# Deeper expert-tile pipeline: eight slots instead of four, with the tile buffers laid over mixer buffers

A Trainium2 kernel in raw Bass, reviewed for correctness before it was run.

## The reference

~~~python
import numpy as np
import jax
import jax.numpy as jnp
def _softmax(x, axis=-1):
    return jax.nn.softmax(x, axis=axis)
def _gelu(x):
    return jax.nn.gelu(x, approximate=True)
def _silu(x):
    return jax.nn.silu(x)
def _sigmoid(x):
    return jax.nn.sigmoid(x)
def _layernorm(x, axis=-1, eps=1e-05):
    m = jnp.mean(x, axis=axis, keepdims=True)
    v = jnp.var(x, axis=axis, keepdims=True)
    return (x - m) / jnp.sqrt(v + eps)
def _scatter_add(tgt, idx, src, axis=0):
    return tgt.at[idx].add(src)
def _segment_sum(src, seg, n):
    return jax.ops.segment_sum(src, seg, n)
kernel_name = 'mk_prb_d2_jaxref_r8_30dc58'
def setup_inputs(seed: int=0):
    np.random.seed(seed)
    _w = jnp.asarray
    def _L0_attn_setup():
        import jax, jax.numpy as jnp
        import numpy as np
        def log_g(x):
            return jnp.where(x >= 0, jnp.log(jax.nn.relu(x) + 0.5), -jax.nn.softplus(-x))
        def parallel_scan_log(log_coeffs, log_values):
            a_star = jnp.pad(jnp.cumsum(log_coeffs, axis=1), ((0, 0), (1, 0), (0, 0)))
            log_h = a_star + jax.lax.cumlogsumexp(log_values - a_star, axis=1)
            return jnp.exp(log_h)[:, 1:]
        key = jax.random.key(seed)
        ks = jax.random.split(key, 7)
        B, T, Din, Dh = (4, 512, 128, 128)
        s = 1.0 / np.sqrt(Din)
        return {'x': jax.random.normal(ks[0], (B, T, Din), dtype=jnp.float32), 'W_f': jax.random.uniform(ks[1], (Dh, Din), jnp.float32, -s, s), 'b_f': jax.random.uniform(ks[2], (Dh,), jnp.float32, -s, s), 'W_i': jax.random.uniform(ks[3], (Dh, Din), jnp.float32, -s, s), 'b_i': jax.random.uniform(ks[4], (Dh,), jnp.float32, -s, s), 'W_h': jax.random.uniform(ks[5], (Dh, Din), jnp.float32, -s, s), 'b_h': jax.random.uniform(ks[6], (Dh,), jnp.float32, -s, s)}
    _L0_attn_in = _L0_attn_setup()
    def _L0_ffn_setup():
        import jax, jax.numpy as jnp
        import numpy as np
        FEATURES = 128
        D_IN = 128
        def fp8_gemm_optimized(x, input_scale, kernel, kernel_scale):
            s_in = input_scale[0]
            s_k = kernel_scale[0]
            x_q = (x.astype(jnp.float32) / s_in).astype(jnp.float8_e4m3fn)
            k_q = (kernel.astype(jnp.float32) / s_k).astype(jnp.float8_e4m3fn)
            y = jnp.dot(x_q.astype(jnp.float32), k_q.astype(jnp.float32), preferred_element_type=jnp.float32)
            return y * (s_in * s_k)
        key = jax.random.key(seed)
        kx, kk, kb = jax.random.split(key, 3)
        x = jax.random.normal(kx, (4, 1024, D_IN), dtype=jnp.float32)
        limit = np.sqrt(6.0 / (D_IN + FEATURES)).astype(np.float32)
        kernel = jax.random.uniform(kk, (D_IN, FEATURES), dtype=jnp.float32, minval=-limit, maxval=limit).astype(jnp.bfloat16)
        input_scale = jnp.ones((1,), dtype=jnp.float32)
        kernel_scale = jnp.ones((1,), dtype=jnp.float32)
        bias = jnp.zeros((FEATURES,), dtype=jnp.bfloat16)
        return {'x': x, 'kernel': kernel, 'input_scale': input_scale, 'kernel_scale': kernel_scale, 'bias': bias}
    _L0_ffn_in = _L0_ffn_setup()
    def _L1_attn_setup():
        import jax, jax.numpy as jnp
        import numpy as np
        import math
        D_MODEL = 128
        EXPAND = 2
        D_INNER = EXPAND * D_MODEL
        HEADDIM = 64
        NHEADS = D_INNER // HEADDIM
        D_STATE = 128
        D_CONV = 4
        CHUNK = 128
        SEQLEN = 512
        BATCH = 1
        CONV_DIM = D_INNER + 2 * (2 * D_STATE)
        D_IN_PROJ = 2 * D_INNER + 2 * (2 * D_STATE) + 2 * NHEADS
        EPS = 1e-05
        def silu(x):
            return x * jax.nn.sigmoid(x)
        def segsum_exp(a):
            T = a.shape[-1]
            m1 = jnp.tril(jnp.ones((T, T), bool), -1)
            s = jnp.cumsum(jnp.where(m1, a[..., :, None], 0.0), axis=-2)
            m0 = jnp.tril(jnp.ones((T, T), bool))
            return jnp.where(m0, jnp.exp(jnp.where(m0, s, 0.0)), 0.0)
        def ssd(x, A, B, C, chunk):
            b, L, h, p = x.shape
            c = L // chunk
            x = x.reshape(b, c, chunk, h, p)
            A = A.reshape(b, c, chunk, h).transpose(0, 3, 1, 2)
            B = B.reshape(b, c, chunk, -1)
            C = C.reshape(b, c, chunk, -1)
            A_cs = jnp.cumsum(A, axis=-1)
            Lmat = segsum_exp(A)
            Y_diag = jnp.einsum('bcln,bcsn,bhcls,bcshp->bclhp', C, B, Lmat, x)
            decay_states = jnp.exp(A_cs[..., -1:] - A_cs)
            states = jnp.einsum('bcln,bhcl,bclhp->bchpn', B, decay_states, x)
            states = jnp.concatenate([jnp.zeros_like(states[:, :1]), states], axis=1)
            decay_chunk = segsum_exp(jnp.pad(A_cs[..., -1], ((0, 0), (0, 0), (1, 0))))
            new_states = jnp.einsum('bhzc,bchpn->bzhpn', decay_chunk, states)
            states, final_state = (new_states[:, :-1], new_states[:, -1])
            Y_off = jnp.einsum('bcln,bchpn,bhcl->bclhp', C, states, jnp.exp(A_cs))
            Y = (Y_diag + Y_off).reshape(b, L, h, p)
            return (Y, final_state)
        key = jax.random.key(seed)
        ks = jax.random.split(key, 8)
        s = 0.02
        u = jax.random.normal(ks[0], (BATCH, SEQLEN, D_MODEL), jnp.float32)
        in_proj_w = jax.random.normal(ks[1], (D_IN_PROJ, D_MODEL), jnp.float32) * s
        conv_w = jax.random.normal(ks[2], (CONV_DIM, 1, D_CONV), jnp.float32) * (1.0 / math.sqrt(D_CONV))
        conv_b = jnp.zeros((CONV_DIM,), jnp.float32)
        dt = jnp.exp(jax.random.uniform(ks[3], (NHEADS,)) * (math.log(0.1) - math.log(0.001)) + math.log(0.001))
        dt = jnp.clip(dt, 0.0001)
        dt_bias = dt + jnp.log(-jnp.expm1(-dt))
        A_log = jnp.log(jax.random.uniform(ks[4], (NHEADS,), minval=1.0, maxval=16.0))
        D = jnp.ones((NHEADS,), jnp.float32)
        fc_D_w = jax.random.normal(ks[5], (NHEADS, D_INNER), jnp.float32) * s
        norm_w = jnp.ones((D_INNER,), jnp.float32)
        out_proj_w = jax.random.normal(ks[6], (D_MODEL, D_INNER), jnp.float32) * s
        return dict(u=u, in_proj_w=in_proj_w, conv_w=conv_w, conv_b=conv_b, dt_bias=dt_bias, A_log=A_log, D=D, fc_D_w=fc_D_w, norm_w=norm_w, out_proj_w=out_proj_w)
    _L1_attn_in = _L1_attn_setup()
    def _L1_ffn_setup():
        import jax, jax.numpy as jnp
        import numpy as np
        E = 8
        TOP_K = 2
        D = 128
        F = 256
        B, S = (2, 256)
        key = jax.random.key(seed)
        k0, k1, k2, k3, k4 = jax.random.split(key, 5)
        return {'hidden_states': jax.random.normal(k0, (B, S, D), dtype=jnp.float32), 'gate_w': jax.random.normal(k1, (D, E), dtype=jnp.float32) * 0.02, 'w1': jax.random.normal(k2, (E, D, F), dtype=jnp.float32) * 0.02, 'w2': jax.random.normal(k3, (E, F, D), dtype=jnp.float32) * 0.02, 'w3': jax.random.normal(k4, (E, D, F), dtype=jnp.float32) * 0.02}
    _L1_ffn_in = _L1_ffn_setup()
    _d = {'L0_attn_x': _L0_attn_in['x'], 'L0_attn_W_f': _L0_attn_in['W_f'], 'L0_attn_b_f': _L0_attn_in['b_f'], 'L0_attn_W_i': _L0_attn_in['W_i'], 'L0_attn_b_i': _L0_attn_in['b_i'], 'L0_attn_W_h': _L0_attn_in['W_h'], 'L0_attn_b_h': _L0_attn_in['b_h'], 'L0_ffn_kernel': _L0_ffn_in['kernel'], 'L0_ffn_input_scale': _L0_ffn_in['input_scale'], 'L0_ffn_kernel_scale': _L0_ffn_in['kernel_scale'], 'L0_ffn_bias': _L0_ffn_in['bias'], 'L1_attn_in_proj_w': _L1_attn_in['in_proj_w'], 'L1_attn_conv_w': _L1_attn_in['conv_w'], 'L1_attn_conv_b': _L1_attn_in['conv_b'], 'L1_attn_dt_bias': _L1_attn_in['dt_bias'], 'L1_attn_A_log': _L1_attn_in['A_log'], 'L1_attn_D': _L1_attn_in['D'], 'L1_attn_fc_D_w': _L1_attn_in['fc_D_w'], 'L1_attn_norm_w': _L1_attn_in['norm_w'], 'L1_attn_out_proj_w': _L1_attn_in['out_proj_w'], 'L1_ffn_gate_w': _L1_ffn_in['gate_w'], 'L1_ffn_w1': _L1_ffn_in['w1'], 'L1_ffn_w2': _L1_ffn_in['w2'], 'L1_ffn_w3': _L1_ffn_in['w3']}
    _x0 = _d['L0_attn_x']
    _d['L0_attn_x'] = jax.random.normal(jax.random.fold_in(jax.random.key(seed), 1), (8, 512, 128), dtype=_x0.dtype)
    del _x0
    return _d
def reference(L0_attn_x, L0_attn_W_f, L0_attn_b_f, L0_attn_W_i, L0_attn_b_i, L0_attn_W_h, L0_attn_b_h, L0_ffn_kernel, L0_ffn_input_scale, L0_ffn_kernel_scale, L0_ffn_bias, L1_attn_in_proj_w, L1_attn_conv_w, L1_attn_conv_b, L1_attn_dt_bias, L1_attn_A_log, L1_attn_D, L1_attn_fc_D_w, L1_attn_norm_w, L1_attn_out_proj_w, L1_ffn_gate_w, L1_ffn_w1, L1_ffn_w2, L1_ffn_w3):
    def _L0_attn_ref(x, W_f, b_f, W_i, b_i, W_h, b_h):
        import jax, jax.numpy as jnp
        import numpy as np
        def log_g(x):
            return jnp.where(x >= 0, jnp.log(jax.nn.relu(x) + 0.5), -jax.nn.softplus(-x))
        def parallel_scan_log(log_coeffs, log_values):
            a_star = jnp.pad(jnp.cumsum(log_coeffs, axis=1), ((0, 0), (1, 0), (0, 0)))
            log_h = a_star + jax.lax.cumlogsumexp(log_values - a_star, axis=1)
            return jnp.exp(log_h)[:, 1:]
        B = x.shape[0]
        Dh = W_f.shape[0]
        f_pre = jnp.einsum('btd,hd->bth', x, W_f) + b_f
        i_pre = jnp.einsum('btd,hd->bth', x, W_i) + b_i
        h_pre = jnp.einsum('btd,hd->bth', x, W_h) + b_h
        diff = jax.nn.softplus(-f_pre) - jax.nn.softplus(-i_pre)
        log_f = -jax.nn.softplus(diff)
        log_i = -jax.nn.softplus(-diff)
        log_h0 = jnp.zeros((B, 1, Dh), dtype=x.dtype)
        log_tilde_h = log_g(h_pre)
        log_values = jnp.concatenate([log_h0, log_i + log_tilde_h], axis=1)
        return parallel_scan_log(log_f, log_values)
    def _L0_ffn_ref(x, kernel, input_scale, kernel_scale, bias):
        import jax, jax.numpy as jnp
        import numpy as np
        FEATURES = 128
        D_IN = 128
        def fp8_gemm_optimized(x, input_scale, kernel, kernel_scale):
            s_in = input_scale[0]
            s_k = kernel_scale[0]
            x_q = (x.astype(jnp.float32) / s_in).astype(jnp.float8_e4m3fn)
            k_q = (kernel.astype(jnp.float32) / s_k).astype(jnp.float8_e4m3fn)
            y = jnp.dot(x_q.astype(jnp.float32), k_q.astype(jnp.float32), preferred_element_type=jnp.float32)
            return y * (s_in * s_k)
        dtype = jnp.bfloat16
        x = x.astype(dtype)
        orig_shape = x.shape
        x2 = x.reshape(-1, x.shape[-1])
        y = fp8_gemm_optimized(x2, input_scale, kernel, kernel_scale)
        y = y.astype(dtype) + bias
        return y.reshape(orig_shape[:-1] + (FEATURES,))
    def _L1_attn_ref(u, in_proj_w, conv_w, conv_b, dt_bias, A_log, D, fc_D_w, norm_w, out_proj_w):
        import jax, jax.numpy as jnp
        import numpy as np
        import math
        D_MODEL = 128
        EXPAND = 2
        D_INNER = EXPAND * D_MODEL
        HEADDIM = 64
        NHEADS = D_INNER // HEADDIM
        D_STATE = 128
        D_CONV = 4
        CHUNK = 128
        SEQLEN = 512
        BATCH = 1
        CONV_DIM = D_INNER + 2 * (2 * D_STATE)
        D_IN_PROJ = 2 * D_INNER + 2 * (2 * D_STATE) + 2 * NHEADS
        EPS = 1e-05
        def silu(x):
            return x * jax.nn.sigmoid(x)
        def segsum_exp(a):
            T = a.shape[-1]
            m1 = jnp.tril(jnp.ones((T, T), bool), -1)
            s = jnp.cumsum(jnp.where(m1, a[..., :, None], 0.0), axis=-2)
            m0 = jnp.tril(jnp.ones((T, T), bool))
            return jnp.where(m0, jnp.exp(jnp.where(m0, s, 0.0)), 0.0)
        def ssd(x, A, B, C, chunk):
            b, L, h, p = x.shape
            c = L // chunk
            x = x.reshape(b, c, chunk, h, p)
            A = A.reshape(b, c, chunk, h).transpose(0, 3, 1, 2)
            B = B.reshape(b, c, chunk, -1)
            C = C.reshape(b, c, chunk, -1)
            A_cs = jnp.cumsum(A, axis=-1)
            Lmat = segsum_exp(A)
            Y_diag = jnp.einsum('bcln,bcsn,bhcls,bcshp->bclhp', C, B, Lmat, x)
            decay_states = jnp.exp(A_cs[..., -1:] - A_cs)
            states = jnp.einsum('bcln,bhcl,bclhp->bchpn', B, decay_states, x)
            states = jnp.concatenate([jnp.zeros_like(states[:, :1]), states], axis=1)
            decay_chunk = segsum_exp(jnp.pad(A_cs[..., -1], ((0, 0), (0, 0), (1, 0))))
            new_states = jnp.einsum('bhzc,bchpn->bzhpn', decay_chunk, states)
            states, final_state = (new_states[:, :-1], new_states[:, -1])
            Y_off = jnp.einsum('bcln,bchpn,bhcl->bclhp', C, states, jnp.exp(A_cs))
            Y = (Y_diag + Y_off).reshape(b, L, h, p)
            return (Y, final_state)
        b, l, _ = u.shape
        zxbcdt = u @ in_proj_w.T
        z = zxbcdt[..., :D_INNER]
        xBC = zxbcdt[..., D_INNER:D_INNER + CONV_DIM]
        dt = zxbcdt[..., D_INNER + CONV_DIM:]
        dt = jnp.concatenate([dt[..., :NHEADS], jnp.flip(dt[..., NHEADS:], axis=1)], axis=0)
        dt = jax.nn.softplus(dt + dt_bias)
        xc = jnp.transpose(xBC, (0, 2, 1))
        xc = jax.lax.conv_general_dilated(xc, conv_w, (1,), [(D_CONV - 1, 0)], feature_group_count=CONV_DIM, dimension_numbers=('NCH', 'OIH', 'NCH'))
        xc = xc + conv_b[None, :, None]
        xBC = silu(jnp.transpose(xc, (0, 2, 1)))
        x = xBC[..., :D_INNER]
        BC = xBC[..., D_INNER:]
        x_og = x
        x2 = jnp.concatenate([x, jnp.flip(x, 1)], axis=0)
        BC = jnp.concatenate([BC[..., :2 * D_STATE], jnp.flip(BC[..., 2 * D_STATE:], 1)], axis=0)
        B = BC[..., :D_STATE]
        C = BC[..., D_STATE:]
        xh = x2.reshape(2 * b, l, NHEADS, HEADDIM)
        A = -jnp.exp(A_log)
        Y, final_state = ssd(xh * dt[..., None], A * dt, B, C, CHUNK)
        y = Y + xh * D[:, None]
        y = y.reshape(2 * b, l, D_INNER)
        y = jnp.concatenate([jnp.zeros_like(y[:, :1]), y[:, :-1]], axis=1)
        y_fw, y_bw = (y[:b], jnp.flip(y[b:], 1))
        fd = x_og @ fc_D_w.T + D
        y = y_fw + y_bw + x_og * jnp.repeat(fd, HEADDIM, axis=-1)
        yg = y * silu(z)
        yn = yg * jax.lax.rsqrt(jnp.mean(yg * yg, axis=-1, keepdims=True) + EPS) * norm_w
        return yn @ out_proj_w.T
    def _L1_ffn_ref(hidden_states, gate_w, w1, w2, w3):
        import jax, jax.numpy as jnp
        import numpy as np
        E = 8
        TOP_K = 2
        D = 128
        F = 256
        B, S = (2, 256)
        b, s, d = hidden_states.shape
        x = hidden_states.reshape(-1, d)
        router_logits = x @ gate_w
        probs = jax.nn.softmax(router_logits, axis=-1)
        top_w, top_i = jax.lax.top_k(probs, TOP_K)
        top_w = top_w / jnp.sum(top_w, axis=-1, keepdims=True)
        out = jnp.zeros_like(x)
        for e in range(E):
            w_e = jnp.sum(jnp.where(top_i == e, top_w, 0.0), axis=-1)
            act = jax.nn.silu(x @ w1[e]) * (x @ w3[e])
            out = out + act @ w2[e] * w_e[:, None]
        return out.reshape(b, s, d)
    x = L0_attn_x
    xn = _layernorm(x, axis=-1)
    x = x + _L0_attn_ref(xn, L0_attn_W_f, L0_attn_b_f, L0_attn_W_i, L0_attn_b_i, L0_attn_W_h, L0_attn_b_h) + _L0_ffn_ref(xn, L0_ffn_kernel, L0_ffn_input_scale, L0_ffn_kernel_scale, L0_ffn_bias)
    xn = _layernorm(x, axis=-1)
    x = x + _L1_attn_ref(xn, L1_attn_in_proj_w, L1_attn_conv_w, L1_attn_conv_b, L1_attn_dt_bias, L1_attn_A_log, L1_attn_D, L1_attn_fc_D_w, L1_attn_norm_w, L1_attn_out_proj_w) + _L1_ffn_ref(xn, L1_ffn_gate_w, L1_ffn_w1, L1_ffn_w2, L1_ffn_w3)
    return x
_drawn_inputs = setup_inputs
def setup_inputs(seed=0):
    import zlib
    import numpy as np
    out = dict(_drawn_inputs(seed))
    spreads = {'L0_ffn_bias': (0.0, 0.1),
     'L1_attn_conv_b': (0.0, 0.1),
     'L1_attn_D': (1.0, 0.6),
     'L1_attn_norm_w': (1.0, 0.6)}
    factors = {'L0_attn_b_f': 8.0,
     'L0_attn_b_i': 8.0,
     'L1_attn_dt_bias': 64.0,
     'L1_attn_A_log': 8.0,
     'L1_attn_fc_D_w': 45.499,
     'L1_ffn_gate_w': 8.0,
     'L1_ffn_w1': 8.0,
     'L1_ffn_w2': 8.0,
     'L1_ffn_w3': 8.0}
    for name, (base, spread) in spreads.items():
        noise = np.random.default_rng([zlib.crc32(name.encode()), seed]).standard_normal(out[name].shape)
        drawn = base * np.exp(spread * noise) if base else spread * noise
        out[name] = jnp.asarray(drawn.astype(out[name].dtype))
    for name, factor in factors.items():
        out[name] = (out[name] * factor).astype(out[name].dtype)
    return out
~~~

## The kernel before

This version passed the check below.

Parts that the change does not touch are left out, as marked.

~~~python
from contextlib import ExitStack
import numpy as np
import concourse.bass as bass
from concourse import mybir
P = 128
B, S, D = 8, 512, 128
NT = S // P
TILES = B * NT
HEADS, HDIM = 4, 64
INNER = HEADS * HDIM
CT = INNER // P
CONV = INNER + 4 * P
TAPS = 4
E, F = 8, 256
TOP = 2
SLOT_TILES = (B * S * TOP + E * (P - 1)) // P + 1
EPS = 1e-5
CLAMP = 40.0
FP8_MIN = 2.0 ** -6
FP8_MAGIC = 1.5 * 2.0 ** 20
STEPS = 2 * NT
PAY = D + 4
DEEP = 4
F32, F32R = mybir.dt.float32, mybir.dt.float32r
BF16, U32, I32 = mybir.dt.bfloat16, mybir.dt.uint32, mybir.dt.int32
ALU, ACT, AX = mybir.AluOpType, mybir.ActivationFunctionType, mybir.AxisListType
XA, XB, BF_, CF_, BB_, CB_ = range(6)
CONV_ORDER = [XA, XB, BF_, BB_, CF_, CB_]
IDENT, AFTER, BEFORE, UPTO, FROM, ONES = range(6)
def shape_constants():
    k = np.arange(P)[:, None]
    j = np.arange(P)[None, :]
    return np.stack([k == j, k > j, k < j, k <= j, k >= j, k + j >= 0], 1).astype(np.float32)
ROUTE_GAP, ROUTE_BOTH, ROUTE_ALL = 14, 15, 43
EX_LAST = (SLOT_TILES - 1) // DEEP * DEEP
def unit(u):
    d, k = u % 2, u // 2
    return d, (k if d == 0 else NT - 1 - k), k
def build(nc, x, w_gates, b_gates, w_fp8, s_in, s_w, b_fp8, w_inT, conv_w, conv_b, dt_bias, a_log, d_skip,
          w_fd, norm_w, w_outT, gate_w, w13, w2, consts, iotas, row_ids, spare_ids, slots_d, pairs_d, rows_d, out):
    with ExitStack() as ctx:
        def sb(name, shape, dt=F32):
            return ctx.enter_context(nc.sbuf_tensor(name, shape, dt))
        def sem(name):
            return ctx.enter_context(nc.semaphore(name))
        bank = [ctx.enter_context(nc.psum_tensor(f"bank{i}", [P, 512], F32)) for i in range(8)]
        conv_ps = bank[0:2]
        seg_ps = bank[2]
        gram_ps = bank[3]
        y_ps = bank[4]
        state_ps = bank[5]
        tm_ps = [bank[5], bank[2], bank[3], bank[4]]
        l0a_ps, l0b_ps = bank[6], bank[7]
        x_all = sb("x_all", [P, TILES, D])
        logits = sb("logits", [P, TILES, E])
        cst = sb("cst", [P, 6, P])
        ident, ones = cst[:, IDENT, :], cst[:, ONES, :]
        wg = sb("wg", [P, 3, P])
        bg = sb("bg", [P, 3])
        kq = sb("kq", [P, P], BF16)
        kraw = sb("kraw", [P, P], BF16)
        b8 = sb("b8", [P, 1], BF16)
        scales = sb("scales", [P, 2])
        iscale = sb("iscale", [P, 2])
        sprod = sb("sprod", [P, 1])
# ... lines 66 to 105 left out
        xs = sb("xs", [P, CT, S + 2])
        bc = sb("bc", [P, 4, S])
        zs = sb("zs", [P, CT, S])
        xtm = sb("xtm", [P, NT, INNER])
        btm = sb("btm", [P, 2, NT, P])
# ... lines 111 to 117 left out
        seg = sb("seg", [P, 2, HEADS, P])
        dec = sb("dec", [P, 2, HEADS, P])
        mm_ = sb("mm_", [P, 2, HEADS, P])
        xdd = sb("xdd", [P, 2, INNER])
        state = sb("state", [P, 2, INNER])
        stt_ = sb("stt_", [P, INNER])
        yo = sb("yo", [P, INNER])
        yt = sb("yt", [P, 2, INNER])
        nb = sb("nb", [P, CT, S])
        skip = sb("skip", [P, CT, S])
        yg = sb("yg", [P, CT, S])
        ms = sb("ms", [P, NT])
        rms = sb("rms", [P, NT])
        ws1 = sb("ws1", [P, E, 2 * F])
        ws2 = sb("ws2", [P, E, CT, D])
        taps = ws1[:].rearrange("p e f -> p (e f)")[:, 0:TAPS * CONV].rearrange("p (k n) -> p k n", k=TAPS)
        iota = sb("iota", [P, SLOT_TILES])
        rev = sb("rev", [P, E])
        taken = [0]
        def reuse(n):
            taken[0] += n
            return work[:, taken[0] - n:taken[0]]
        def te(x):
            return x.rearrange("p (t e) -> p t e", e=E)
        stage = reuse(2 * TOP * NT * PAY).rearrange("p (q k t w) -> p q k t w", q=2, k=TOP, t=NT)
        oh, score, both, pos = (te(reuse(TILES * E)) for _ in range(4))
        picks = [te(reuse(TILES * E)) for _ in range(TOP)]
        totals, running = (reuse(TILES * E).rearrange("p (e t) -> p e t", e=E) for _ in range(2))
        begun = te(reuse(SLOT_TILES * E))
        best = sb("best", [P, TOP, TILES])
        low = sb("low", [P, TILES])
        weight = sb("weight", [P, TOP, TILES])
        count_i = sb("count_i", [P, E], I32)
        need = sb("need", [P, E])
        upto_e = sb("upto_e", [P, E])
        base = sb("base", [P, E])
        posf = sb("posf", [P, TOP, TILES])
        slot = sb("slot", [P, TOP, TILES], U32)
        tile_ef = sb("tile_ef", [P, SLOT_TILES])
        tile_e = sb("tile_e", [P, SLOT_TILES], I32)
        ids = sb("ids", [P, TOP, TILES, 1], I32)
        spare = sb("spare", [P, PAY])
        xe = sb("xe", [P, DEEP, PAY])
        xeT = sb("xeT", [P, 2, P])
        to_row = sb("to_row", [P, DEEP, 1], U32)
        sg = seg[:].rearrange("p a h l -> p (a h l)")[:, 0:2 * F].rearrange("p (q f) -> p q f", q=2)
        hid = dec[:].rearrange("p a h l -> p (a h l)")[:, 0:2 * F].rearrange("p (q f) -> p q f", q=2)
        hidT = mm_[:].rearrange("p a h l -> p (a h l)")[:, 0:2 * F].rearrange("p (q f) -> p q f", q=2)
        ye = yt[:].rearrange("p a (c d) -> p (a c) d", d=D)
        pair = xdt[:].rearrange("p d c (a w) -> p (d c a) w", w=D).rearrange("p (q t k) w -> p q t k w", q=2, k=TOP)
        ld_x0, ld_x, ld_a, ld_b, out_st = sem("ld_x0"), sem("ld_x"), sem("ld_a"), sem("ld_b"), sem("out_st")
        prep_v, prep_p, prep_s, prep_m, uh_r, ul_r = (
            sem(n) for n in ("prep_v", "prep_p", "prep_s", "prep_m", "uh_r", "ul_r"))
        bst, bag, var_e, rs = sem("bst"), sem("bag"), sem("var_e"), sem("rs")
        xn_r, tr1, xnT_r, pre_mm, pre_r = sem("xn_r"), sem("tr1"), sem("xnT_r"), sem("pre_mm"), sem("pre_r")
        cl_r, ex_r, ln_r, sp_r, df_r = sem("cl_r"), sem("ex_r"), sem("ln_r"), sem("sp_r"), sem("df_r")
        lh_r, cd_r, ed_r, ld_r, spd_r, li_r, gt_r = (sem(n) for n in ("lh_r", "cd_r", "ed_r", "ld_r", "spd_r", "li_r", "gt_r"))
        g_r, v_r, h_r = sem("g_r"), sem("v_r"), sem("h_r")
        q_v, q_p, ffn_mm, y_r, yb_r, hs_r = (sem(n) for n in ("q_v", "q_p", "ffn_mm", "y_r", "yb_r", "hs_r"))
        trh, x1_r, xn2_r, tr2, uT_r, lg_mm, lg_r = (sem(n) for n in ("trh", "x1_r", "xn2_r", "tr2", "uT_r", "lg_mm", "lg_r"))
        dt_mm, dt_v, dt_s, ea_mm, ea_r = (sem(n) for n in ("dt_mm", "dt_v", "dt_s", "ea_mm", "ea_r"))
        cv_mm, cv_r, tm_mm, tm_r, g_mm, gm_r, fd_mm, sk_r, nb_r, xdt_r = (
            sem(n) for n in ("cv_mm", "cv_r", "tm_mm", "tm_r", "g_mm", "gm_r", "fd_mm", "sk_r", "nb_r", "xdt_r"))
        seg_r, seg_mm, dec_r, m_r, xdd_r, yd_mm, st_mm, stp_r, st_r, yo_r, yt_r, sh_mm = (
            sem(n) for n in ("seg_r", "seg_mm", "dec_r", "m_r", "xdd_r", "yd_mm", "st_mm", "stp_r", "st_r", "yo_r", "yt_r", "sh_mm"))
        nbs_r, ya_r, yg_r, sq_r, ms_mm, ms_r, rms_r, pj_mm, acc_r = (
            sem(n) for n in ("nbs_r", "ya_r", "yg_r", "sq_r", "ms_mm", "ms_r", "rms_r", "pj_mm", "acc_r"))
        ld_w, ld_t, slots_zero, rows_st, ids_in = (
            sem(n) for n in ("ld_w", "ld_t", "slots_zero", "rows_st", "ids_in"))
        ld_stage, scattered, pair_in = ([sem(f"{n}{q}") for q in range(2)] for n in ("ld_stage", "scattered", "pair_in"))
        xe_in, y_out = ([sem(f"{n}{q}") for q in range(DEEP)] for n in ("xe_in", "y_out"))
        route, gap_exp, rank_mm = sem("route"), sem("gap_exp"), sem("rank_mm")
        xeT_mm, xeT_r, row_r, h_mm, sg_r, hid_r, hidT_mm, hidT_r, y_mm, ye_r = (
            sem(n) for n in ("xeT_mm", "xeT_r", "row_r", "h_mm", "sg_r", "hid_r", "hidT_mm", "hidT_r", "y_mm",
                             "ye_r"))
        carried = sem("carried")
        sum1, sum2, spare_r = sem("sum1"), sem("sum2"), sem("spare_r")
        per_batch = {1: [dt_mm, pj_mm, ea_mm, ea_r, ms_mm, ms_r, rms_r],
                     2: [dt_s, g_mm, gm_r, fd_mm, sk_r, nb_r, xdt_r, nbs_r, ya_r, yg_r, sq_r],
                     4: [tm_mm, tm_r, stp_r, acc_r],
                     5: [dt_v],
                     6: [xdd_r, st_mm, st_r, yo_r],
                     8: [cv_mm, cv_r, seg_r, seg_mm, dec_r, m_r, yd_mm, yt_r, sh_mm]}
        block = ctx.enter_context(nc.Block())
        loads_a = [(cst[:], consts), (wg[:], w_gates), (bg[:], b_gates), (kraw[:], w_fp8), (b8[:], b_fp8),
                   (scales[:, 0:1], s_in.partition_broadcast(P)), (scales[:, 1:2], s_w.partition_broadcast(P))]
        loads_b = [(w_in[:], w_inT), (taps, conv_w.partition_broadcast(P)), (cb[:], conv_b),
                   (dtb[:, 0:HEADS], dt_bias.partition_broadcast(P)), (dtb[:, HEADS:], dt_bias.partition_broadcast(P)),
                   (a_neg[:, 0:HEADS], a_log.partition_broadcast(P)), (a_neg[:, HEADS:], a_log.partition_broadcast(P)),
                   (dcol[:], d_skip), (wfd[:], w_fd), (nw[:], norm_w), (wout[:], w_outT), (gate[:], gate_w)]
        @block.sync
        def _(sp):
            def store(b):
                sp.wait_ge(sum2, NT * (b + 1))
                sp.dma_start(out[b].rearrange("(t p) d -> p t d", p=P),
                             x_all[:, NT * b:NT * b + NT, :]).then_inc(out_st, 16)
            def load_x(b, done):
                sp.dma_start(x_all[:, NT * b:NT * b + NT, :], x[b].rearrange("(t p) d -> p t d", p=P)).then_inc(done, 16)
            load_x(0, ld_x0)
            for dst, src in loads_a:
                sp.dma_start(dst, src).then_inc(ld_a, 16)
            for dst, src in loads_b:
                sp.dma_start(dst, src).then_inc(ld_b, 16)
            for b in range(1, B):
                load_x(b, ld_x)
            sp.wait_ge(prep_m, 5)
            sp.dma_start(ws1[:], w13).then_inc(ld_w, 16)
            sp.dma_start(ws2[:], w2).then_inc(ld_w, 16)
            sp.wait_ge(spare_r, 1)
            sp.dma_start(spare[:, D:D + 1].bitcast(I32), spare_ids).then_inc(ld_t, 16)
            sp.dma_start(ids[:, :, :, 0], row_ids).then_inc(ld_t, 16)
            sp.dma_start(iota[:], iotas).then_inc(ld_t, 16)
            sp.wait_ge(ld_t, 48)
            sp.dma_start(slots_d.rearrange("(t p) w -> p t w", p=P),
                         spare[:].unsqueeze(1).to_broadcast([P, SLOT_TILES, PAY])).then_inc(slots_zero, 16)
            with sp.Fori(0, B) as b:
                sp.wait_ge(xn2_r, 4 * b + 4)
                sp.dma_start(rows_d[bass.ds(b * NT, NT), :, :].rearrange("t p d -> p t d"), xn[:]).then_inc(rows_st, 16)
            sp.wait_ge(rows_st, 16 * B)
            for b in range(B):
                if b >= 2:
                    sp.wait_ge(scattered[b % 2], 16 * NT * TOP * (b // 2))
                for k in range(TOP):
                    sp.dma_start(stage[:, b % 2, k, :, 0:D],
                                 rows_d[b * NT:(b + 1) * NT].rearrange("t p d -> p t d")).then_inc(ld_stage[b % 2], 16)
            for one in scattered:
                sp.wait_ge(one, 16 * NT * TOP * B // 2)
            slot_tiles = slots_d.rearrange("(t p) w -> t p w", p=P)
            def load_tile(i, n, free):
                if free:
                    sp.wait_ge(xeT_mm, i - DEEP + 1)
                    sp.wait_ge(row_r, i - DEEP + 1)
                sp.dma_start(xe[:, n, :], slot_tiles[bass.ds(i, 1)].rearrange("a p w -> p (a w)")).then_inc(xe_in[n], 16)
            for n in range(DEEP):
                load_tile(n, n, False)
            with sp.Fori(1, SLOT_TILES // DEEP) as group:
                for n in range(DEEP):
                    load_tile(group * DEEP + n, n, True)
            for one in y_out:
                sp.wait_ge(one, 16 * SLOT_TILES // DEEP)
            by_token = pairs_d[0:B * S * TOP].rearrange("(g t p k) d -> g p t k d", p=P, k=TOP, t=NT)
            for b in range(B):
                if b >= 2:
                    sp.wait_ge(sum2, NT * (b - 1))
                sp.dma_start(pair[:, b % 2], by_token[b]).then_inc(pair_in[b % 2], 16)
                if b >= 1:
                    store(b - 1)
            store(B - 1)
            sp.wait_ge(out_st, 16 * B)
        @block.tensor
        def _(pe):
            def l0_transpose(b):
                pe.wait_ge(xn_r, 4 * b + 4)
                if not (isinstance(b, int) and b == 0):
                    pe.wait_ge(uh_r, b)
                for j in range(NT):
                    mm = nc.tensor.transpose(l0a_ps[:, j * P:(j + 1) * P], xn[:, j, :], ident)
                mm.then_inc(tr1, 1)
            def l0_gates(b, g):
                pe.wait_ge(xnT_r, b + 1)
                ps = (l0b_ps, l0a_ps, l0b_ps)[g]
                if g == 0 and not (isinstance(b, int) and b == 0):
                    pe.wait_ge(lg_r, b)
                if g == 2:
                    pe.wait_ge(pre_r, 3 * b + 1)
                nc.tensor.matmul(ps[:], wg[:, g, :], xnT[:], start=True, stop=True).then_inc(pre_mm, 1)
            def l0_ffn(b):
                pe.wait_ge(pre_r, 3 * b + 2)
                pe.wait_ge(q_p, 2 * b + 2)
                nc.tensor.matmul(l0a_ps[:], kq[:], xq[:], start=True, stop=True).then_inc(ffn_mm, 1)
            def l0_back(b):
                pe.wait_ge(pre_r, 3 * b + 3)
                pe.wait_ge(hs_r, b + 1)
                for j in range(NT):
                    mm = nc.tensor.transpose(l0b_ps[:, j * P:(j + 1) * P], hT[:, j * P:(j + 1) * P], ident)
                mm.then_inc(trh, 1)
            def l0_u(b):
                pe.wait_ge(y_r, b + 1)
                pe.wait_ge(xn2_r, 4 * b + 4)
                for j in range(NT):
                    mm = nc.tensor.transpose(l0a_ps[:, j * P:(j + 1) * P], xn[:, j, :], ident)
                mm.then_inc(tr2, 1)
# ... lines 300 to 315 left out
            def mx_conv(b, n):
# ... lines 317 to 331 left out
                for part, (w, u) in enumerate(((hi, uT_hi), (lo, uT_hi), (hi, uT_lo))):
                    if part == 2 and n == 0:
                        pe.wait_ge(ul_r, b)
                    for k, one in enumerate(w):
                        mm = nc.tensor.matmul(ps[:], one, u[:, first + k:first + k + S],
                                              start=(part == 0 and k == 0), stop=(part == 2 and k == len(w) - 1))
                mm.then_inc(cv_mm, 1)
            def mx_timemajor(b, n):
                pe.wait_ge(cv_r, 8 * b + 4)
                pe.wait_ge(*((ms_r, b), (acc_r, 4 * b), (sk_r, 2 * b + 1), (sk_r, 2 * b + 2))[n])
                for q in range(4):
# ... lines 343 to 345 left out
                    else:
                        src = bc[:, 2 * (n - 2), q * P:(q + 1) * P]
                    mm = nc.tensor.transpose(tm_ps[n][:, q * P:(q + 1) * P], src, ident)
                mm.then_inc(tm_mm, 1)
            def mx_gram(b, d):
# ... lines 351 to 353 left out
                for c in range(NT):
                    mm = nc.tensor.matmul(ps[:, c * P:(c + 1) * P], bc[:, 2 * d, c * P:(c + 1) * P],
                                          bc[:, 2 * d + 1, c * P:(c + 1) * P], start=True, stop=True)
                mm.then_inc(g_mm, 1)
            def mx_sums(b):
# ... lines 359 to 384 left out
            def mx_output(b, u):
# ... lines 386 to 391 left out
                if k > 0:
                    pe.wait_ge(st_r, 6 * b + 2 * (k - 1) + d + 1)
                    nc.tensor.matmul(y_ps[:, 0:INNER], bc[:, 2 * d + 1, c * P:(c + 1) * P], state[:, d, :],
                                     start=True, stop=True)
                pe.wait_ge(m_r, 8 * b + u + 1)
                for h in range(HEADS):
                    mm = nc.tensor.matmul(y_ps[:, INNER + h * HDIM:INNER + (h + 1) * HDIM], mm_[:, u % 2, h, :],
                                          xdt[:, d, c, h * HDIM:(h + 1) * HDIM], start=True, stop=True)
                mm.then_inc(yd_mm, 1)
            def mx_state(b, u):
                d, c, k = unit(u)
# ... lines 403 to 408 left out
            def mx_shift(b, u):
# ... lines 410 to 413 left out
                for ct in range(CT):
                    mm = nc.tensor.matmul(conv_ps[ct][:, first:last], yt[:, u % 2, ct * P:(ct + 1) * P],
                                          cst[:, IDENT, first - lo:last - lo], start=False, stop=(u == STEPS - 1),
                                          skip_group_check=True)
# ... lines 418 to 456 left out
                mx_clear(b, 0)
                mx_clear(b, 1)
                mx_segments(b, 0)
                for u in range(STEPS):
                    if u + 1 < STEPS:
                        mx_segments(b, u + 1)
                    if u >= 1:
                        mx_shift(b, u - 1)
                    if u == 4:
                        l0(l0_back)
                    if u == 7:
                        l0(l0_u)
                    mx_output(b, u)
                    if u < STEPS - 2:
                        mx_state(b, u)
                    if u == 0:
                        l0(l0_ffn)
                mx_shift(b, STEPS - 1)
                if nxt is not None:
                    l0_logits(nxt)
                    mx_head(b + 1)
                mx_project(b)
            def mx_head(b):
                mx_dt(b)
                mx_conv(b, 0)
                mx_conv(b, 1)
            def layer0(b):
                l0_transpose(b)
                for g in range(3):
                    l0_gates(b, g)
                l0_ffn(b)
                l0_back(b)
                l0_u(b)
                l0_logits(b)
            def ranks():
                pe.wait_ge(route, ROUTE_BOTH)
                pe.wait_ge(lg_r, B)
                nc.tensor.matmul(l0a_ps[:, 0:TILES * E], cst[:, BEFORE, :], both.rearrange("p t e -> p (t e)"),
                                 start=True, stop=True)
                nc.tensor.matmul(l0b_ps[:, 0:TILES * E], ones, both.rearrange("p t e -> p (t e)"),
                                 start=True, stop=True).then_inc(rank_mm, 1)
            def ex_transpose(i, n, first):
                pe.wait_ge(xe_in[n], (i - n) * (16 // DEEP) + 16)
                if not first:
                    pe.wait_ge(xeT_r, i - 1)
                nc.tensor.transpose(bank[n % 2][:, 0:P], xe[:, n, 0:D], ident).then_inc(xeT_mm, 1)
            def tile_expert(i):
                return pe.value_load(tile_e[0:1, bass.ds(i, 1)], min_val=0, max_val=E - 1)
            def ex_hidden(i, n, first, e):
                pe.wait_ge(xeT_r, i + 1)
                if not first:
                    pe.wait_ge(hid_r, i - 1)
                nc.tensor.matmul(bank[2 + n % 2][:], xeT[:, n % 2, :],
                                 ws1[:, bass.ds(e, 1), :].rearrange("p a f -> p (a f)"),
                                 start=True, stop=True).then_inc(h_mm, 1)
            def ex_hiddenT(i, n, first):
                pe.wait_ge(hid_r, i + 1)
                if not first:
                    pe.wait_ge(hidT_r, i - 1)
                for f in range(CT):
                    mm = nc.tensor.transpose(bank[4 + n % 2][:, f * P:(f + 1) * P], hid[:, n % 2, f * P:(f + 1) * P], ident)
                mm.then_inc(hidT_mm, 1)
            def ex_out(i, n, first, e):
                pe.wait_ge(hidT_r, i + 1)
                if not first:
                    pe.wait_ge(ye_r, i - 1)
                for f in range(CT):
                    mm = nc.tensor.matmul(bank[6 + n % 2][:, 0:D], hidT[:, n % 2, f * P:(f + 1) * P],
                                          ws2[:, bass.ds(e, 1), f, :].rearrange("p a d -> p (a d)"),
                                          start=(f == 0), stop=(f == CT - 1))
                mm.then_inc(y_mm, 1)
            def ex_step(i, n):
                known = isinstance(i, int)
                if not known or i < SLOT_TILES:
                    e_hidden = tile_expert(i)
                if not known or i - 3 >= 0:
                    e_out = tile_expert(i - 3)
                if not known or i + 1 < SLOT_TILES:
                    ex_transpose(i + 1, (n + 1) % DEEP, known and i < 1)
                if not known or 0 <= i - 2 < SLOT_TILES:
                    ex_hiddenT(i - 2, (n - 2) % DEEP, known and i - 2 < 2)
                if not known or i - 3 >= 0:
                    ex_out(i - 3, (n - 3) % DEEP, known and i - 3 < 2, e_out)
                if not known or i < SLOT_TILES:
                    ex_hidden(i, n, known and i < 2, e_hidden)
            def experts():
# ... lines 543 to 550 left out
                with pe.Fori(1, EX_LAST // DEEP) as group:
                    for n in range(1, DEEP + 1):
                        ex_step(group * DEEP + n, n % DEEP)
                for i in range(EX_LAST + 1, SLOT_TILES + 3):
                    ex_step(i, i % DEEP)
            pe.wait_ge(ld_a, 16 * len(loads_a))
# ... lines 557 to 566 left out
        def _(v):
# ... lines 568 to 684 left out
            def mx_output(b, u):
                d, c, k = unit(u)
                v.wait_ge(yd_mm, 8 * b + u + 1)
                if u >= 2:
                    v.wait_ge(sh_mm, 8 * b + u - 1)
                if k == 0:
                    v.tensor_copy(yt[:, u % 2, :], y_ps[:, INNER:]).then_inc(yt_r, 1)
                    return
                v.tensor_tensor(yo[:].rearrange("p (h q) -> p h q", h=HEADS),
                                y_ps[:, 0:INNER].rearrange("p (h q) -> p h q", h=HEADS),
                                ea[:, d, c, :].unsqueeze(2).to_broadcast([P, HEADS, HDIM]), ALU.mult).then_inc(yo_r, 1)
                v.wait_ge(yo_r, 6 * b + u - 1)
                v.tensor_tensor(yt[:, u % 2, :], yo[:], y_ps[:, INNER:], ALU.add).then_inc(yt_r, 1)
            def mx_state(b, u):
                d, c, k = unit(u)
# ... lines 700 to 715 left out
            def mx_gate(b):
# ... lines 717 to 720 left out
                for ct in range(CT):
                    v.wait_ge(ya_r, 2 * b + ct + 1)
                    v.tensor_tensor(yg[:, ct, :], skip[:, ct, :], zs[:, ct, :], ALU.mult).then_inc(yg_r, 1)
            def mx_finish(b):
                v.wait_ge(ms_mm, b + 1)
# ... lines 726 to 773 left out
            def routing():
# ... lines 775 to 793 left out
                    then(v.tensor_tensor(picks[k], over_t(rev[:]), over_e(low[:]), ALU.is_equal))
                    if k == 0:
                        then(v.tensor_scalar(score, picks[0], -3.0e38, None, ALU.mult))
                        then(v.tensor_tensor(pos, score, logits[:], ALU.add))
                then(v.tensor_tensor(weight[:, 1, :], best[:, 1, :], best[:, 0, :], ALU.subtract), ROUTE_GAP)
                then(v.tensor_tensor(both, picks[0], picks[1], ALU.add), ROUTE_BOTH)
                v.wait_ge(gap_exp, 1)
                then(v.tensor_scalar(low[:], weight[:, 1, :], 1.0, None, ALU.add))
                then(v.reciprocal(weight[:, 0, :], low[:]))
                then(v.tensor_tensor(weight[:, 1, :], weight[:, 1, :], weight[:, 0, :], ALU.mult))
                v.wait_ge(rank_mm, 1)
                then(v.tensor_copy(totals.rearrange("p e t -> p t e"),
                                   l0b_ps[:, 0:TILES * E].rearrange("p (t e) -> p t e", e=E)))
                for e in range(E):
                    v.tensor_tensor_scan(running[:, e, :], cst[:, ONES, 0:TILES], totals[:, e, :], 0.0,
                                         ALU.mult, ALU.add).then_inc(route, 1)
                steps[0] += E
                v.wait_ge(route, steps[0])
                then(v.tensor_scalar(count_i[:], running[:, :, TILES - 1], float(P - 1), None, ALU.add))
                then(v.tensor_scalar(count_i[:], count_i[:], 7, None, ALU.arith_shift_right))
                then(v.tensor_copy(need[:], count_i[:]))
                then(v.tensor_tensor_scan(upto_e[:], cst[:, ONES, 0:E], need[:], 0.0, ALU.mult, ALU.add))
                then(v.tensor_tensor(base[:], upto_e[:], need[:], ALU.subtract))
                then(v.tensor_tensor(running, running, totals, ALU.subtract))
                then(v.scalar_tensor_tensor(running, base[:].unsqueeze(2).to_broadcast([P, E, TILES]), float(P),
                                            running, ALU.mult, ALU.add))
                then(v.tensor_tensor(pos, running.rearrange("p e t -> p t e"),
                                     l0a_ps[:, 0:TILES * E].rearrange("p (t e) -> p t e", e=E), ALU.add))
                for k in range(TOP):
                    then(v.tensor_tensor(score, picks[k], pos, ALU.mult))
                    then(v.tensor_reduce(posf[:, k, :], score, AX.X, ALU.add))
                then(v.tensor_copy(slot[:], posf[:]))
                then(v.tensor_tensor(begun, base[:].unsqueeze(1).to_broadcast([P, SLOT_TILES, E]),
                                     iota[:].unsqueeze(2).to_broadcast([P, SLOT_TILES, E]), ALU.is_le))
                then(v.tensor_reduce(tile_ef[:], begun, AX.X, ALU.add))
                then(v.tensor_scalar(tile_e[:], tile_ef[:], -1.0, None, ALU.add), ROUTE_ALL)
            def ex_product(i, n, first):
                v.wait_ge(sg_r, i + 1)
                if not first:
                    v.wait_ge(hidT_mm, i - 1)
                v.tensor_tensor(hid[:, n % 2, :], sg[:, n % 2, :], bank[2 + n % 2][:, F:], ALU.mult).then_inc(hid_r, 1)
            def ex_rows(i, n, first):
                v.wait_ge(xe_in[n], (i - n) * (16 // DEEP) + 16)
                if not first:
                    v.wait_ge(y_out[n], (i - n) * (16 // DEEP))
                v.tensor_copy(to_row[:, n, :], xe[:, n, D:D + 1].bitcast(U32)).then_inc(row_r, 1)
            def ex_result(i, n, first):
                v.wait_ge(y_mm, i + 1)
                if not first:
                    v.wait_ge(y_out[n], (i - n) * (16 // DEEP))
                v.tensor_copy(ye[:, n, :], bank[6 + n % 2][:, 0:D]).then_inc(ye_r, 1)
            def ex_step(i, n):
                known = isinstance(i, int)
                if not known or i < SLOT_TILES:
                    ex_rows(i, n, known and i < DEEP)
                    ex_product(i, n, known and i < 2)
                if not known or i >= 3:
                    ex_result(i - 3, (n - 3) % DEEP, known and i - 3 < DEEP)
            def experts():
                for i in range(DEEP + 3):
                    ex_step(i, i % DEEP)
                with v.Fori(1, EX_LAST // DEEP) as group:
                    for n in range(3, DEEP + 3):
                        ex_step(group * DEEP + n, n % DEEP)
                for i in range(EX_LAST + 3, SLOT_TILES + 3):
                    ex_step(i, i % DEEP)
            def combine():
                for b in range(B):
                    v.wait_ge(pair_in[b % 2], 16 * (b // 2 + 1))
                    for k, done in enumerate((sum1, sum2)):
                        if k == 1:
                            v.wait_ge(sum1, NT * (b + 1))
                        for j in range(NT):
                            t = b * NT + j
                            v.scalar_tensor_tensor(x_all[:, t, :], pair[:, b % 2, j, k, :], weight[:, k, t:t + 1],
                                                   x_all[:, t, :], ALU.mult, ALU.add).then_inc(done, 1)
            def prep_fp8():
                v.wait_ge(ld_a, 16 * len(loads_a))
                v.reciprocal(iscale[:], scales[:]).then_inc(prep_v, 1)
                v.tensor_tensor(sprod[:], scales[:, 0:1], scales[:, 1:2], ALU.mult).then_inc(prep_v, 1)
                v.tensor_scalar(bg[:, 0:2], bg[:, 0:2], -1.0, None, ALU.mult).then_inc(prep_v, 1)
                v.wait_ge(prep_v, 3)
                v.tensor_scalar(xqs[:, 0:P], kraw[:], iscale[:, 1:2], None, ALU.mult).then_inc(prep_v, 1)
                v.wait_ge(prep_v, 4)
                v.tensor_scalar(magic[:, 0:P].bitcast(U32), xqs[:, 0:P].bitcast(U32), 0x7F800000, None,
                                ALU.bitwise_and).then_inc(prep_v, 1)
                v.wait_ge(prep_v, 5)
                v.tensor_scalar(magic[:, 0:P], magic[:, 0:P], FP8_MIN, FP8_MAGIC, ALU.max, ALU.mult).then_inc(prep_v, 1)
            def prep_mixer_a():
                v.wait_ge(ld_b, 16 * len(loads_b))
                v.tensor_tensor(taps, taps, w_in[:, INNER:INNER + CONV].unsqueeze(1).to_broadcast([P, TAPS, CONV]),
                                ALU.mult).then_inc(prep_m, 1)
# ... lines 886 to 922 left out
        def _(s):
# ... lines 924 to 969 left out
            def mx_conv(b, n):
# ... lines 971 to 974 left out
                if n == 2:
                    s.wait_ge(yd_mm, 8 * b)
                if n == 6:
                    s.wait_ge(yg_r, 2 * b)
                ps = conv_ps[n % 2]
                if n >= 6:
                    act(zs[:, n - 6, :], ps[:], ACT.Silu).then_inc(cv_r, 1)
                    return
                q = CONV_ORDER[n]
                dst = xs[:, q, 1:S + 1] if q < CT else bc[:, q - CT, :]
                act(dst, ps[:], ACT.Silu, bias=cb[:, q:q + 1]).then_inc(cv_r, 1)
            def mx_timemajor(b, n):
# ... lines 987 to 1039 left out
            def ex_step(i, n):
                known = isinstance(i, int)
                if not known or i + 1 < SLOT_TILES:
                    ex_xT(i + 1, (n + 1) % DEEP, known and i + 1 < 2)
                if not known or i < SLOT_TILES:
                    s.wait_ge(h_mm, i + 1)
                    if not known or i >= 2:
# ... lines 1047 to 1058 left out
            def experts():
# ... lines 1060 to 1062 left out
                with s.Fori(1, EX_LAST // DEEP) as group:
                    for n in range(DEEP):
                        ex_step(group * DEEP + n, n)
                for i in range(EX_LAST, SLOT_TILES + 2):
                    ex_step(i, i % DEEP)
            nc.scalar.preload_act_table_set("natural_log_exp_and_others")
# ... lines 1069 to 1089 left out
        def _(g):
# ... lines 1091 to 1167 left out
            def ex_scatter(i, n):
# ... lines 1169 to 1171 left out
                g.indirect_dma_start(pairs_d, bass.IndirectOffsetOnAxis(ap=to_row[:, n, :], axis=0),
                                     ye[:, n, :], None, bounds_check=B * S * TOP - 1,
                                     oob_is_err=False).then_inc(y_out[n], 16)
            def experts():
                with g.Fori(0, SLOT_TILES // DEEP) as group:
                    for n in range(DEEP):
                        ex_scatter(group * DEEP + n, n)
            g.sem_inc(carried, 1)
            for per, sems in per_batch.items():
                for one in sems:
                    g.sem_inc(one, per)
            g.memset(spare[:], 0.0).then_inc(spare_r, 1)
            g.memset(eps[:], EPS)
# ... lines 1185 to 1203 left out
def kernel(L0_attn_x, L0_attn_W_f, L0_attn_b_f, L0_attn_W_i, L0_attn_b_i, L0_attn_W_h, L0_attn_b_h, L0_ffn_kernel,
# ... lines 1205 to 1214 left out
    ins = {
# ... lines 1216 to 1234 left out
        "spare_ids": (B * S * TOP + np.arange(P, dtype=np.int32)).reshape(P, 1),
        "iotas": np.broadcast_to(np.arange(SLOT_TILES, dtype=np.float32), (P, SLOT_TILES)),
    }
    ins = {k: np.ascontiguousarray(v) for k, v in ins.items()}
    nc = bacc.Bacc("TRN2", target_bir_lowering=False, num_devices=1)
    aps = {k: nc.dram_tensor(f"in_{k}", v.shape, mybir.dt.from_np(v.dtype), kind="ExternalInput").ap()
           for k, v in ins.items()}
    out = nc.dram_tensor("out", (B, S, D), F32, kind="ExternalOutput").ap()
    slots_d = nc.dram_tensor("slots", (SLOT_TILES * P, PAY), F32, kind="Internal").ap()
    pairs_d = nc.dram_tensor("pairs", (B * S * TOP + P, D), F32, kind="Internal").ap()
    rows_d = nc.dram_tensor("rows", (TILES, P, D), F32, kind="Internal").ap()
# ... lines 1246 to 1249 left out
~~~

## The change

The expert phase streams 72 slot tiles from DRAM, runs each through its expert and scatters the result rows back. The change raises the ring depth from four to eight, so more tile loads and row scatters can be in flight. To pay for it, `xe` moves onto the mixer's `bc` and `ye` onto `zs`, both idle by then, and a wait on `yd_mm` holds back the first loads. The semaphore targets are rewritten as a trip number times 16, so that they do not depend on how the depth divides 16.

~~~diff
--- before.py
+++ after.py
@@ -19,9 +19,9 @@
 FP8_MIN = 2.0 ** -6
 FP8_MAGIC = 1.5 * 2.0 ** 20
 STEPS = 2 * NT
 PAY = D + 4
-DEEP = 4
+DEEP = 8
 F32, F32R = mybir.dt.float32, mybir.dt.float32r
 BF16, U32, I32 = mybir.dt.bfloat16, mybir.dt.uint32, mybir.dt.int32
 ALU, ACT, AX = mybir.AluOpType, mybir.ActivationFunctionType, mybir.AxisListType
 XA, XB, BF_, CF_, BB_, CB_ = range(6)
@@ -156,15 +156,15 @@
         tile_ef = sb("tile_ef", [P, SLOT_TILES])
         tile_e = sb("tile_e", [P, SLOT_TILES], I32)
         ids = sb("ids", [P, TOP, TILES, 1], I32)
         spare = sb("spare", [P, PAY])
-        xe = sb("xe", [P, DEEP, PAY])
+        xe = bc[:].rearrange("p g s -> p (g s)")[:, 0:DEEP * PAY].rearrange("p (n w) -> p n w", n=DEEP)
         xeT = sb("xeT", [P, 2, P])
         to_row = sb("to_row", [P, DEEP, 1], U32)
         sg = seg[:].rearrange("p a h l -> p (a h l)")[:, 0:2 * F].rearrange("p (q f) -> p q f", q=2)
         hid = dec[:].rearrange("p a h l -> p (a h l)")[:, 0:2 * F].rearrange("p (q f) -> p q f", q=2)
         hidT = mm_[:].rearrange("p a h l -> p (a h l)")[:, 0:2 * F].rearrange("p (q f) -> p q f", q=2)
-        ye = yt[:].rearrange("p a (c d) -> p (a c) d", d=D)
+        ye = zs[:].rearrange("p a (c d) -> p (a c) d", d=D)
         pair = xdt[:].rearrange("p d c (a w) -> p (d c a) w", w=D).rearrange("p (q t k) w -> p q t k w", q=2, k=TOP)
         ld_x0, ld_x, ld_a, ld_b, out_st = sem("ld_x0"), sem("ld_x"), sem("ld_a"), sem("ld_b"), sem("out_st")
         prep_v, prep_p, prep_s, prep_m, uh_r, ul_r = (
             sem(n) for n in ("prep_v", "prep_p", "prep_s", "prep_m", "uh_r", "ul_r"))
@@ -239,8 +239,9 @@
                     sp.wait_ge(scattered[b % 2], 16 * NT * TOP * (b // 2))
                 for k in range(TOP):
                     sp.dma_start(stage[:, b % 2, k, :, 0:D],
                                  rows_d[b * NT:(b + 1) * NT].rearrange("t p d -> p t d")).then_inc(ld_stage[b % 2], 16)
+            sp.wait_ge(yd_mm, 8 * (B + 1))
             for one in scattered:
                 sp.wait_ge(one, 16 * NT * TOP * B // 2)
             slot_tiles = slots_d.rearrange("(t p) w -> t p w", p=P)
             def load_tile(i, n, free):
@@ -253,9 +254,9 @@
             with sp.Fori(1, SLOT_TILES // DEEP) as group:
                 for n in range(DEEP):
                     load_tile(group * DEEP + n, n, True)
             for one in y_out:
-                sp.wait_ge(one, 16 * SLOT_TILES // DEEP)
+                sp.wait_ge(one, 16 * (SLOT_TILES // DEEP))
             by_token = pairs_d[0:B * S * TOP].rearrange("(g t p k) d -> g p t k d", p=P, k=TOP, t=NT)
             for b in range(B):
                 if b >= 2:
                     sp.wait_ge(sum2, NT * (b - 1))
@@ -495,9 +496,9 @@
                                  start=True, stop=True)
                 nc.tensor.matmul(l0b_ps[:, 0:TILES * E], ones, both.rearrange("p t e -> p (t e)"),
                                  start=True, stop=True).then_inc(rank_mm, 1)
             def ex_transpose(i, n, first):
-                pe.wait_ge(xe_in[n], (i - n) * (16 // DEEP) + 16)
+                pe.wait_ge(xe_in[n], (i - n) // DEEP * 16 + 16)
                 if not first:
                     pe.wait_ge(xeT_r, i - 1)
                 nc.tensor.transpose(bank[n % 2][:, 0:P], xe[:, n, 0:D], ident).then_inc(xeT_mm, 1)
             def tile_expert(i):
@@ -832,16 +833,16 @@
                 if not first:
                     v.wait_ge(hidT_mm, i - 1)
                 v.tensor_tensor(hid[:, n % 2, :], sg[:, n % 2, :], bank[2 + n % 2][:, F:], ALU.mult).then_inc(hid_r, 1)
             def ex_rows(i, n, first):
-                v.wait_ge(xe_in[n], (i - n) * (16 // DEEP) + 16)
+                v.wait_ge(xe_in[n], (i - n) // DEEP * 16 + 16)
                 if not first:
-                    v.wait_ge(y_out[n], (i - n) * (16 // DEEP))
+                    v.wait_ge(y_out[n], (i - n) // DEEP * 16)
                 v.tensor_copy(to_row[:, n, :], xe[:, n, D:D + 1].bitcast(U32)).then_inc(row_r, 1)
             def ex_result(i, n, first):
                 v.wait_ge(y_mm, i + 1)
                 if not first:
-                    v.wait_ge(y_out[n], (i - n) * (16 // DEEP))
+                    v.wait_ge(y_out[n], (i - n) // DEEP * 16)
                 v.tensor_copy(ye[:, n, :], bank[6 + n % 2][:, 0:D]).then_inc(ye_r, 1)
             def ex_step(i, n):
                 known = isinstance(i, int)
                 if not known or i < SLOT_TILES:
~~~

## The check

The check is the build for the chip, then a run in the instruction-level simulator with its race detector on. The run must end, and the outputs must be finite and agree with the reference within bounds. The ways it can end:

A. it passes
B. a data race: two accesses to the same memory (SBUF, PSUM or DRAM) that nothing orders, a PSUM bank conflict among them
C. a semaphore race: a wait that different increments can meet, or an increment or clear that is not ordered with a wait and can change what the wait sees
D. deadlock or hang: instructions wait on each other for ever, whether the build finds the cycle, the simulator stops, or the run times out
E. NaN or inf turns up in an output or on the way
F. wrong values: finite, but they differ from the reference by more than the check allows
G. a read of memory that was never written or still holds another tile's data, or an access out of bounds
H. the build refuses the kernel: no space, an operand or instruction that the hardware rules do not allow, or a check of the builder such as low-precision accumulation
I. the chip stops the program with an error

## The review, before the run

**`xe` over `bc` (highest risk).** ACT writes `bc` in `mx_conv`. The visible readers are all on PE: `mx_timemajor`, `mx_gram` and the C slices in `mx_output`. The new writer is the SP DMA.

- The guard is `sp.wait_ge(yd_mm, 8 * (B + 1))`, placed before the eight unguarded loads.
- `per_batch` adds 8 to `yd_mm` in advance. The wait `8 * b + u + 1` therefore only makes sense with mixer batches numbered 1 to 8.
- The final count is 8 + 64 = 72, which is exactly the target. No proper subset of increments can meet it, and it cannot hang.
- The last `bc` read (u = 7) precedes the matmul that carries the increment. The Trainium skill (TensorE: Matmul & The Clock Gate) says matmuls complete in program order, so the earlier reads are covered.
- ACT's own rewrite of `bc` relies on the same edge, `s.wait_ge(yd_mm, 8 * b)` at n == 2. ACT's writes precede those PE reads through `cv_r`.
- `mx_head` runs only convs 0 and 1, which go to `xs`.

**`ye` over `zs`.** ACT writes `zs` in convs 6 and 7, and DVE reads it in `mx_gate`. `ex_result` writes it, also on DVE. Between them lies the chain `yg_r`, squares, `ms_mm`, and `v.wait_ge(ms_mm, b + 1)` in `mx_finish`. ACT's write guard, `s.wait_ge(yg_r, 2 * b)`, names no reader other than the gate.

**Shapes.** `bc` has 4*512 = 2048 columns and `xe` needs 8*132 = 1056. `zs` gives 2*4 = 8 rows of 128. Both are F32, so the U32 bitcast of column D keeps its size. SBUF use falls, and eight more semaphores bring the total to about 128.

**Trips.** `SLOT_TILES` = 9208//128 + 1 = 72, which 8 divides. `EX_LAST` = 64.

- SP: 0..7, then groups 1..8 cover 8..71.
- Pool: groups 0..8 of eight cover 0..71.
- DVE: 0..10, loop 11..66, tail 67..74.
- PE: loop 9..64, tail 65..74; the prologue must cover up to 8.
- ACT: loop 8..63, tail 64..73; the prologue must cover 0..7.
- The PE and ACT prologues are not shown. They must follow `DEEP`, as DVE's does.

**Semaphore targets.** `(i - n) // DEEP * 16 + 16` gives 16 for tiles 0..7 and 32 for tiles 8..15. In the wrapped DVE steps (loop n = 8, 9, 10, slot 0..2), i - n is 8*group + 8, a multiple of 8. For `ex_result` at loop n = 10, the slot is 7 and the tile is 8*group + 7, which also fits. The final target 16*9 = 144 matches nine scatters per slot.

**Reuse in flight.** A reload waits for both `xeT_mm` and `row_r` at i - 7, so both readers of tile i - 8 are finished. `to_row` and `ye` wait for the scatter of tile i - 8 on their own `y_out[n]`. Each slot keeps its own semaphore. The shown two-deep buffers and banks use n % 2. Eight is even, so parity still follows i, and their i - 1 waits do not involve `DEEP`.

**Deadlock.** `ex_rows(8)` needs scatter 0, which needs `ex_result(0)`, issued at DVE step 3. Stage loads precede SP's new wait, and nothing visible in the mixer needs what SP does after it.

**DRAM and numerics.** Scatter rows are unique and spare rows are dropped by `bounds_check`, as before. The arithmetic is unchanged.

**Least trust.** `(i - n) // DEEP` is now a floor division on a loop-register expression. The old form used only a multiply, and 16//8 = 2 would still have been right. If the builder cannot lower it, the build stops. The dividend is always an exact non-negative multiple of eight, so any sound lowering gives the group number. The loop bodies also double, which adds some register pressure. After that come the hidden lines, where another reader of `bc` or `zs` would be a race.

A 79%, B 6%, C 2%, D 2%, E 0.5%, F 1.5%, G 1%, H 7%, I 1%.

Forecast: A.

## The result

The version passed the check.

## Which parts matter

Each of these was run through the same check:

- the change without its part at lines 257 to 257 (from `sp.wait_ge(one, 16 * SLOT_TILES // DEEP)`) of the kernel before: passed the check
- the change without its part at lines 499 to 499 (from `pe.wait_ge(xe_in[n], (i - n) * (16 // DEEP) + 16)`) of the kernel before: passed the check
- the change without its part at lines 836 to 843 (from `v.wait_ge(xe_in[n], (i - n) * (16 // DEEP) + 16)`) of the kernel before: passed the check

## Why

The kernel passes because each part of the new ring still has an ordering edge for every reuse, and because the semaphore targets count 16 per trip of a slot, as the old formulas also do at a depth of eight.

**`xe` laid over `bc`.** In the printed code, ACT writes `bc` in `mx_conv` and PE reads it in `mx_timemajor`, `mx_gram` and `mx_output`. The new writer is the SP load.

The edge is `sp.wait_ge(yd_mm, 8 * (B + 1))`, placed before the first `load_tile`. `per_batch` puts 8 on `yd_mm`, and eight mixer batches add 8 each, so the total is 72 and the target is 72. The wait opens only when the last batch has finished its last `mx_output`.

In that function the read of `bc[:, 2 * d + 1, ...]` stands before the matmul that carries `.then_inc(yd_mm, 1)`, on the same engine. ACT already relied on this semaphore when it rewrote `bc`, in `s.wait_ge(yd_mm, 8 * b)`.

A target of `8 * B` would open the wait while PE may still read `bc` for the last batch (not run). No run leaves out the wait or the overlay. Whether the `scattered` waits behind it would have given the order by themselves is not settled.

**`ye` laid over `zs`.** The last printed reader of `zs` is the DVE product in `mx_gate`, and the new writer is `ex_result`, also on DVE. `mx_finish` then waits with `v.wait_ge(ms_mm, b + 1)`. The middle of the chain from `yg_r` to `ms_mm` is not printed, so that link is inferred from the names and the pass.

**Reuse inside the ring.** The load of tile i waits for `xeT_mm` and `row_r` at i - 7, which means both readers of tile i - 8 are done. `to_row` and `ye` wait on `y_out[n]`, one semaphore per slot, for the scatter of tile i - 8.

That scatter needs `ex_result(i - 8)`. DVE issues it in step i - 5, before `ex_rows(i)` in step i, so nothing waits on itself. At a depth of three, `ex_rows(i)` would wait for the scatter of tile i - 3, whose `ex_result` stands after it in the same step. That would be a hang (not run).

**Trips.** `SLOT_TILES` is 9208 // 128 + 1 = 72, which is nine groups of eight. SP covers 0..7 and then 8..71. Pool covers nine groups. DVE covers steps 0..10, 11..66 and 67..74. The two-deep buffers use `n % 2`, and eight is even.

**Targets.** The three runs with a part left out decide here: each passed.

- At depth 8, `16 * SLOT_TILES // DEEP` is 1152 // 8 = 144, and `16 * (SLOT_TILES // DEEP)` is also 144.
- `i - n` is a multiple of 8, say 8g. The old form gives 8g * 2 + 16, and the new one gives g * 16 + 16.

So these rewrites change no value at this depth. The per-tile waits would differ at a depth that does not divide 16; the final `y_out` target is the same in both forms at any depth that divides 72. At six, `16 // DEEP` is 2 and the old wait would be 12g + 16, which falls short of 16g + 16 (not run).

The pass also shows that the builder accepts `//` on a loop expression. The PE and ACT prologues are not printed; only the pass speaks for them.

## On a chip

The pass says nothing about whether eight slots run faster than four; nothing shown times the kernel. The Trainium skill (DMA: Bandwidth & Descriptors) warns that DMAs in flight on one semaphore can fill each other's count, and the ring avoids that with one `xe_in` and one `y_out` per slot. No chip run is shown.

## The review in hindsight

The forecast was right. The main step was the count for the overlay: "The final count is 8 + 64 = 72, which is exactly the target", joined to the observation that the `bc` read stands before the matmul that carries the increment. The reuse check, "both readers of tile i - 8 are finished", closed the second risk.

The place given the least trust was the floor division on a loop expression, with 7% for a refused build. The build took it. The review had already noted that "16//8 = 2 would still have been right", and the runs with those lines left out confirm that the old forms work at this depth.

One small weakness remains: "adds some register pressure" was offered without a count. The chain behind `zs` was stated as fact although its middle is not printed, but the pass agrees with it.

## What to carry to other kernels

When a ring buffer is laid over an older buffer, find the old buffer's last reader and last writer on each engine, and check that the new writer waits for counts reachable only after those accesses have completed, pre-loaded increments included. When a ring depth changes, recompute every semaphore target with the real depth, since a rewritten formula may have the same value, as three parts did here. Check too that the trip count divides by the new depth and that each slot keeps its own DMA semaphore.
